# A change to a kernel

A Trainium2 kernel in raw Bass. Each change is traced through the code before it is run; then its result is given, and at the end why.

## The inputs

From the reference program:

~~~python
kernel_name = 'mk_early_fusion_d2_tok_img1024_r4_f647a9'
~~~

The reference program's inputs, by name, type and shape:

~~~text
x: float32 [32, 3, 128, 128]
txt: float32 [32, 32, 256]
L0_tok_Wp: float32 [256, 768]
L0_tok_b: float32 [256]
L0_attn_w_down_q: float32 [128, 256]
L0_attn_w_down_kv: float32 [128, 256]
L0_attn_w_up_q: float32 [1024, 128]
L0_attn_w_up_k: float32 [1024, 128]
L0_attn_w_up_v: float32 [1024, 128]
L0_attn_w_out: float32 [256, 1024]
L0_attn_ln_scale: float32 [256]
L0_attn_ln_bias: float32 [256]
L0_ffn_ln1_g: float32 [256]
L0_ffn_ln1_b: float32 [256]
L0_ffn_ln2_g: float32 [256]
L0_ffn_ln2_b: float32 [256]
L0_ffn_Wq: float32 [256, 256]
L0_ffn_bq: float32 [256]
L0_ffn_Wk: float32 [256, 256]
L0_ffn_bk: float32 [256]
L0_ffn_Wv: float32 [256, 256]
L0_ffn_bv: float32 [256]
L0_ffn_Wp: float32 [256, 256]
L0_ffn_bp: float32 [256]
L0_ffn_gate_W: float32 [256, 8]
L0_ffn_gate_b: float32 [8]
L0_ffn_exp_W1: float32 [8, 256, 1024]
L0_ffn_exp_b1: float32 [8, 1024]
L0_ffn_exp_W2: float32 [8, 1024, 256]
L0_ffn_exp_b2: float32 [8, 256]
L1_attn_Wqkvg: float32 [1024, 256]
L1_attn_bqkvg: float32 [1024]
L1_attn_wave_frequency: float32 [16]
L1_attn_wave_damping: float32 [16]
L1_attn_wave_phase: float32 [16]
L1_attn_field_coupling: float32 [16, 16]
L1_attn_Wout: float32 [256, 256]
L1_attn_bout: float32 [256]
L1_ffn_w_gate: int32 [768, 256]
L1_ffn_w_up: int32 [768, 256]
L1_ffn_w_down: int32 [256, 768]
~~~

## The kernel

This version passes the check below. Parts that the changes do not touch are left out, as marked.

~~~python
from contextlib import ExitStack
import numpy as np
import concourse.bass as bass
from concourse import mybir
F32 = mybir.dt.float32
BF16 = mybir.dt.bfloat16
I32 = mybir.dt.int32
U32 = mybir.dt.uint32
ALU = mybir.AluOpType
ACT = mybir.ActivationFunctionType
AX_X = mybir.AxisListType.X
P = 128
# ... lines 13 to 17 left out
KD = D // P
GB = 4
G = B // GB
GT = GB * T
PATCH = 768
KP = PATCH // P
NH = 16
DH = 64
NCH = NH // 2
DM = 16
# ... lines 28 to 62 left out
class Ring:
# ... lines 64 to 69 left out
    def before(self, g, m, at_end=False):
# ... lines 71 to 73 left out
    def bank(self, m):
        return self.banks[m % self.n]
    def wait_free(self, eng, g, m, at_end=False):
        eng.wait_ge(self.drained[m % self.n], self.before(g, m, at_end))
    def wait_drained(self, eng, g, m):
        eng.wait_ge(self.drained[m % self.n], self.before(g, m) + 1)
    def wait_filled(self, eng, g, m, at_end=False):
        if m < 0 and isinstance(g, int) and g == 0:
            return
        eng.wait_ge(self.filled[m % self.n], self.before(g, m, at_end) + 1)
    def fill(self, ins, m):
        ins.then_inc(self.filled[m % self.n], 1)
    def drain(self, ins, m):
        ins.then_inc(self.drained[m % self.n], 1)
    def end(self):
        return [x + (self.per_group // self.n) * self.groups for x in self.base]
def program(nc, a, out, upto=9):
    top = ExitStack()
    with top:
# ... lines 93 to 99 left out
        def ring(first, n, per_group, gap=None, late=2, groups=G):
# ... lines 101 to 110 left out
        hnT = big.take([P, KD, G, GT])
# ... lines 112 to 128 left out
        def ln_vector_stats(src, g, l):
            if not (isinstance(l, int) and l == 0):
                nc.vector.wait_ge(ln_mean, l)
            nc.vector.sem_inc(ln_turn, 1)
# ... lines 133 to 135 left out
        def ln_vector_mean(v, l):
# ... lines 137 to 140 left out
            v.sem_inc(ln_turn, 1)
# ... lines 142 to 172 left out
        def ln_pool_add(pool, add, g, l):
# ... lines 174 to 176 left out
            else:
                pool.sem_inc(ln_added, 1)
        def ln_tensor(pe, r, g, l, m, at_end=False):
            pe.wait_ge(ln_row, l + 1)
            for k in range(KD):
# ... lines 182 to 185 left out
                r.fill(last, m + k)
        def ln_scalar(act, r, g, l, m, which, dst_g, at_end=False):
            if not (isinstance(l, int) and l == 0):
                act.wait_ge(ln_stored, 16 * l)
            for k in range(KD):
# ... lines 191 to 196 left out
                r.drain(ins, m + k)
                act.wait_ge(r.drained[(m + k) % r.n], r.before(g, m + k, at_end) + 1)
                act.sem_inc(ln_out, 1)
            act.dma_start(hnT[:, :, dst_g, :], lnT[:]).then_inc(ln_stored, 16)
# ... lines 201 to 210 left out
        w = {n: work1.take(s) for n, s in (
            ("wdq", [P, KD, P]), ("wdkv", [P, KD, P]), ("wuq", [P, HID]), ("wuqs", [P, HID]),
# ... lines 213 to 215 left out
        cq = work1.take([P, GT])
        ckv = work1.take([P, GT])
# ... lines 218 to 224 left out
        with ExitStack() as ph:
# ... lines 226 to 236 left out
            with block:
                @block.sync
                def _(sp):
                    sp.dma_start(wpT, a["wpT"]).then_inc(wp_loaded, 16)
                    sp.dma_start(patches[:, 0], a["patches"][0]).then_inc(x_loaded[0], 16)
                    for dst, src in ((posb, "pos2"), (tokb, "tokb"), (ident, "ident"), (gb, "gb")):
                        sp.dma_start(dst, a[src]).then_inc(const_ready, 16)
# ... lines 244 to 253 left out
                def _(pe):
                    def embed(i, s):
                        g = 2 * i + s
                        pe.wait_ge(x_loaded[s % 2], 16 * (i + s // 2) + 16)
                        for p in range(2):
                            re.wait_free(pe, g, p)
                            for k in range(KP):
                                last = nc.tensor.matmul(re.bank(p)[:, 0:D], patches[:, s % 2, k, p * P:(p + 1) * P],
                                                        wpT[:, k, :], start=(k == 0), stop=(k == KP - 1))
# ... lines 263 to 273 stand in the diff
                        pair(i, True)
                    pair(LAST, False)
                @block.vector
                def _(v):
                    def rows_in(g):
                        for p in range(2):
                            re.wait_filled(v, g, p)
# ... lines 281 to 284 left out
                            re.drain(last, p)
# ... lines 286 to 288 left out
                    def pair(i, more):
                        for s in range(2):
                            g = 2 * i + s
                            if s == 0 or more:
                                rows_in(g + 1)
                            ln_vector_rows(v, h, True, g, g, rn, 0)
                            if s == 0 or more:
# ... lines 296 to 309 left out
                def _(pool):
                    def turn(g, more):
                        if more:
# ... lines 313 to 329 left out
        def attention_vector_max(v, rs, seq, g, n):
            rs.wait_filled(v, g, n)
            sc = rs.bank(n)[0:T, 0:GT].rearrange("p (b k) -> p b k", b=GB)
            nc.vector.tensor_reduce(mx[:, n % RING, :], sc, AX_X, ALU.max, negate=True).then_inc(att_max, 1)
        def attention_scalar_exp(act, rs, rt, seq, g, n):
            s = n % RING
            act.wait_ge(att_max, seq(g, n) + 1)
            rt.wait_filled(act, g, n - RING)
            for b in range(GB):
                last = nc.scalar.activation(prob[:, s, b, :], rs.bank(n)[0:T, b * T:(b + 1) * T], ACT.Exp,
                                            bias=mx[:, s, b:b + 1])
            rs.drain(last, n)
        def attention_vector_sum(v, rs, seq, g, n):
            s = n % RING
            rs.wait_drained(v, g, n)
            nc.vector.tensor_reduce(sm[:, s, :], prob[:, s], AX_X, ALU.add).then_inc(att_sum, 1)
            v.wait_ge(att_sum, seq(g, n) + 1)
            nc.vector.reciprocal(inv[:, s, :], sm[:, s, :]).then_inc(att_inv, 1)
        def attention_pool_norm(pool, seq, g, n):
            s = n % RING
            pool.wait_ge(att_inv, seq(g, n) + 1)
            nc.gpsimd.tensor_tensor(prob[:, s], prob[:, s], inv[:, s, :].unsqueeze(2).broadcast_to([T, GB, T]),
                                    ALU.mult).then_inc(att_norm, 1)
        def attention_tensor_T(pe, rt, seq, g, n):
            s = n % RING
            pe.wait_ge(att_norm, seq(g, n) + 1)
            rt.wait_free(pe, g, n)
            for b in range(GB):
                last = nc.tensor.transpose(rt.bank(n)[0:T, b * T:(b + 1) * T], prob[:, s, b, :], ident[0:T, 0:T])
            rt.fill(last, n)
        def attention_scalar_T(act, rt, seq, g, n, pair):
            rt.wait_filled(act, g, n)
            pair((n - RING) // 2)
            nc.scalar.activation(probT[:, n % RING, :], rt.bank(n)[0:T, 0:GT], ACT.Copy).then_inc(att_T, 1)
            act.wait_ge(att_T, seq(g, n) + 1)
            act.sem_inc(rt.drained[n % rt.n], 1)
# ... lines 366 to 372 left out
        with ExitStack() as ph:
            down, q_rot, k_rot, o_cols, z_made = (
                sem(n) for n in ("down", "q_rot", "k_rot", "o_cols", "z_made"))
# ... lines 376 to 383 left out
                count[bank] -= N_START // 2
            rs = ring(2, 2, NH)
            rt = ring(4, 1, NH)
            ro = ring(5, 1, GB)
            rv = ring(6, 2, NCH)
            def start_items(g, first):
                return (ra, 0, 0) if first else (rp, g - 1, START_M)
# ... lines 391 to 399 stand in the diff
            with block:
                @block.sync
                def _(sp):
                    for n in wB:
                        sp.dma_start(wB[n][:], a[n]).then_inc(wB_loaded, 16)
                    sp.dma_start(bB[:], a["bB"]).then_inc(wB_loaded, 16)
                    sp.wait_ge(wB_loaded, 16 * len(wB) + 16)
                @block.tensor
                def _(pe):
                    def proj(g, c, i, first):
                        r_, gg, m = proj_item(g, c, i, first)
                        r_.wait_free(pe, gg, m)
                        lhsT = w[("wuq", "wuqs", "wuk", "wuks")[i]][:, c * P:(c + 1) * P]
                        r_.fill(nc.tensor.matmul(r_.bank(m)[:, 0:GT], lhsT, (cq, cq, ckv, ckv)[i][:],
                                                 start=True, stop=True), m)
                    def scores(g, n):
                        c, hh = n // 2, n % 2
                        if hh == 0:
                            pe.wait_ge(q_rot, NCH * g + c + 1)
                            pe.wait_ge(k_rot, NCH * g + c + 1)
                        rs.wait_free(pe, g, n)
                        for b in range(GB):
                            cols = slice(b * T, (b + 1) * T)
                            last = nc.tensor.matmul(rs.bank(n)[0:T, cols], qrot[:, c % 2, cols],
                                                    krot[:, c % 2, hh, cols], start=True, stop=True)
                        rs.fill(last, n)
                    def values(g, c):
                        rv.wait_free(pe, g, c)
                        pe.wait_ge(att_T, seq(g, 2 * c + 1) + 1)
                        for hh in range(2):
                            n = 2 * c + hh
                            for b in range(GB):
                                last = nc.tensor.matmul(
                                    rv.bank(c)[hh * DH:(hh + 1) * DH, b * T:(b + 1) * T],
# ... lines 434 to 461 stand in the diff
                        if 0 <= n - LAV < NH and (n - LAV) % 2 == 1:
                            values(g, (n - LAV) // 2)
                    def output(g, b):
                        pe.wait_ge(o_cols, NCH * g + NCH)
                        ro.wait_free(pe, g, b)
                        for c in range(NCH):
# ... lines 468 to 493 stand in the diff
                    body(G - 1, True, False)
                    for b in range(GB):
                        output(G - 1, b)
                    ln_tensor(pe, rp, G - 1, 2 * G - 1, START_M)
                @block.vector
                def _(v):
                    def rope(g, c, i, first):
                        prod = (qprod, kprod)[i]
                        if not (first and c == 0):
                            v.wait_ge((q_rot, k_rot)[i], NCH * g + c)
                        for j, table in enumerate((("ropeCq", "ropeSq"), ("ropeC", "ropeS"))[i]):
                            r_, gg, m = proj_item(g, c, 2 * i + j, first)
                            r_.wait_filled(v, gg, m)
                            ins = nc.vector.tensor_tensor(
                                prod[:, j, :].rearrange("p (b t) -> p b t", b=GB),
                                r_.bank(m)[:, 0:GT].rearrange("p (b t) -> p b t", b=GB),
                                w[table][:].unsqueeze(1).broadcast_to([P, GB, T]), ALU.mult)
                            r_.drain(ins, m)
                        if i == 1:
                            for j in range(2):
                                r_, gg, m = proj_item(g, c, 2 * i + j, first)
                                r_.wait_drained(v, gg, m)
                            if not (first and c < 2):
                                rs.wait_filled(v, g, 2 * (c - 2) + 1)
                            for hh in range(2):
                                rows = slice(hh * DH, (hh + 1) * DH)
# ... lines 520 to 530 stand in the diff
                        if b == GB - 1:
# ... lines 532 to 557 stand in the diff
                    body(G - 1, True, False)
                    for b in range(GB):
                        output(G - 1, b)
                    l = 2 * G - 1
                    ln_vector_stats(h, G - 1, l)
                    ln_vector_mean(v, l)
                    ln_vector_rows(v, h, True, G - 1, l, rp, LN_M)
                @block.gpsimd
                def _(pool):
                    def add_q(g, c, first):
                        for j in range(2):
                            r_, gg, m = proj_item(g, c, j, first)
                            r_.wait_drained(pool, gg, m)
                        if not (first and c < 2):
# ... lines 572 to 580 stand in the diff
                                add_q(g, n // 2 + 2, False)
                            if norm and n == 7:
# ... lines 583 to 592 stand in the diff
                    body(G - 1, True, False)
                    ln_pool_rstd(pool, 2 * G - 1)
                    ln_pool_add(pool, False, G - 1, 2 * G - 1)
                @block.scalar
                def _(act):
                    def lagging(g, n):
                        if 0 <= n - LT < NH:
                            attention_scalar_T(act, rt, seq, g, n - LT, lambda c: rv.wait_filled(act, g, c))
                        if 0 <= n - LAV < NH and (n - LAV) % 2 == 1:
                            c = (n - LAV) // 2
                            rv.wait_filled(act, g, c)
# ... lines 604 to 625 stand in the diff
                                ln_scalar(act, rp, g, G + g - 1, LN_M, 1, g - 1)
                            if norm and n == LAV + 1:
# ... lines 628 to 641 stand in the diff
                    body(G - 1, True, False)
                    ln_scalar(act, rp, G - 1, 2 * G - 1, START_M, 1, G - 1)
                    act.wait_ge(ln_stored, 16 * 2 * G)
        if upto < 2:
            final(nc, sem, h, out)
            return
        rank = perm.take([T, G, GB, TOPK])
# ... lines 649 to 656 left out
        with ExitStack() as ph:
# ... lines 658 to 662 left out
            V2 = work.take([T, GB, NCH, 2, 2 * DM])
# ... lines 664 to 695 left out
            OUT_M, OUT_LAST = START_M + N_START, START_M
# ... lines 697 to 700 left out
            rs = ring(2, 2, NH)
            rt = ring(4, 2, NH)
            rv = ring(6, 2, NCH)
            def start_items(g, first):
                return (ra, 0, 0) if first else (rp, g - 1, START_M)
# ... lines 706 to 716 left out
            with block:
                @block.sync
                def _(sp):
# ... lines 720 to 733 left out
                    sp.sem_inc(zz_stored, 1)
                    sp.dma_start(slab, hnT[:, :, 0, :]).then_inc(slab_loaded, 16)
                    sp.wait_ge(projected, 1)
                    sp.dma_start(slab, hnT[:, :, 1, :]).then_inc(slab_loaded, 16)
                    with sp.Fori(1, G - 1) as g:
                        after(g - 1)
                        sp.wait_ge(projected, g + 1)
                        sp.dma_start(slab, hnT[:, :, g + 1, :]).then_inc(slab_loaded, 16)
# ... lines 742 to 746 left out
                def _(pe):
                    def scores(g, n):
                        pe.wait_ge(kmasked, NH * g + n + 1)
                        rs.wait_free(pe, g, n)
                        nc.tensor.matmul(rs.bank(n)[0:T, 0:GT], identb, causalb.rearrange("p b k -> p (b k)"),
                                         start=True, stop=False)
                        for b in range(GB):
                            cols = slice(b * T, (b + 1) * T)
                            last = nc.tensor.matmul(rs.bank(n)[0:T, cols], qT[:, n // HC, cols],
                                                    kmask[:, n % 2, cols], start=False, stop=(b == GB - 1))
                        rs.fill(last, n)
                    def values(g, j):
                        m = 2 * j // HC
                        if 2 * j % HC == 0:
                            rv.wait_free(pe, g, pair_item(j))
                        pe.wait_ge(att_T, seq2(g, 2 * j + 1) + 1)
                        quad = (j % (HC // 2)) * 2 * DM
                        for b in range(GB):
                            for hh in range(2):
                                n = 2 * j + hh
                                last = nc.tensor.matmul(
                                    rv.banks[m][quad:quad + 2 * DM, b * T:(b + 1) * T], V2[:, b, j, hh, :],
                                    probT[:, n % RING, b * T:(b + 1) * T], start=(hh == 0), stop=(hh == 1))
                        rv.fill(last, pair_item(j))
                    def gate(g, last_):
                        pe.wait_ge(ln_out, 2 * norm_index(g) + 2)
                        _, gg, m0 = norm_items(g, last_)
                        m = m0 + 2
                        rp.wait_free(pe, gg, m)
# ... lines 776 to 780 left out
                        rp.fill(last, m)
                    def prefix(g, last_):
                        pe.wait_ge(gate_oh, g + 1)
                        _, gg, m0 = norm_items(g, last_)
                        m = m0 + 3
                        rp.wait_free(pe, gg, m)
                        cols = ohs.rearrange("p b e -> p (b e)")
                        nc.tensor.matmul(rp.bank(m)[0:T, 0:GB * E], c2["tri"], cols, start=True, stop=True)
                        rp.fill(nc.tensor.matmul(rp.bank(m)[0:T, GB * E:2 * GB * E], ones, cols, start=True, stop=True), m)
                    def lagging(g, n):
                        if 0 <= n - LT < NH:
                            attention_tensor_T(pe, rt, seq2, g, n - LT)
                        if 0 <= n - LAV < NH and (n - LAV) % 2 == 1:
                            values(g, (n - LAV) // 2)
                    def start(g, first, between):
                        r_, gg, m0 = start_items(g, first)
                        pe.wait_ge(slab_loaded, 16 * g + 16)
                        for m in range(4):
                            r_.wait_free(pe, gg, m0 + m)
# ... lines 800 to 803 left out
                            r_.fill(last, m0 + m)
                            between(m)
                        for j in range(2):
                            r_.wait_free(pe, gg, m0 + 4 + j)
# ... lines 808 to 813 left out
                            r_.fill(last, m0 + 4 + j)
                        r_.wait_filled(pe, gg, m0 + 5)
                        pe.sem_inc(projected, 1)
                        pe.wait_ge(q_ready, KD * g + KD)
                        scores(g, 0)
                    def body(g, norm, more):
                        for n in range(NH):
                            if norm and n == LN2_STEP:
                                ln_tensor(pe, rp, g, norm_index(g - 1), LN_M)
                            if norm and n == GATE1_STEP:
                                gate(g - 1, False)
                            if norm and n == GATE2_STEP:
                                prefix(g - 1, False)
                            if n + 1 < NH:
                                scores(g, n + 1)
                            lagging(g, n)
                        if more:
                            start(g + 1, False, lambda k: lagging(g, NH + k))
                        else:
                            for k in range(4):
                                lagging(g, NH + k)
                        pe.wait_ge(y_cols, KD * g + KD)
                        m0 = OUT_M if more else OUT_LAST
                        for j in range(2):
                            m = m0 + j
# ... lines 839 to 845 left out
                            rp.fill(last, m)
# ... lines 847 to 857 left out
                def _(v):
                    def mask_keys(g, n):
                        if n % HC == 0:
                            v.wait_ge(k_ready, KD * g + n // HC + 1)
                        if not (n < 2 and isinstance(g, int) and g == 0):
                            rs.wait_filled(v, g, n - 2)
                        nc.vector.tensor_scalar(kmask[:, n % 2, :], kT[:, n // HC, :], c2["hmask"][:, n % HC:n % HC + 1],
                                                None, ALU.mult).then_inc(kmasked, 1)
                    def gate_top(g, last_):
                        _, gg, m0 = norm_items(g, last_)
                        m = m0 + 2
                        rp.wait_filled(v, gg, m)
                        rp.drain(nc.vector.tensor_tensor(
                            lg, rp.bank(m)[0:T, 0:GB * E].rearrange("p (b e) -> p b e", b=GB),
                            c2["gateb"].unsqueeze(1).broadcast_to([T, GB, E]), ALU.add), m)
                        rp.wait_drained(v, gg, m)
                        v.sem_inc(ln_turn, 1)
# ... lines 875 to 878 left out
                        v.sem_inc(ln_turn, 1)
# ... lines 880 to 895 left out
                    def gate_place(g, last_):
# ... lines 897 to 900 left out
                        _, gg, m0 = norm_items(g, last_)
                        m = m0 + 3
                        rp.wait_filled(v, gg, m)
# ... lines 904 to 909 left out
                        rp.drain(nc.vector.tensor_tensor(
                            rk, rp.bank(m)[0:T, 0:GB * E].rearrange("p (b e) -> p b e", b=GB), base, ALU.add), m)
                        rp.wait_drained(v, gg, m)
# ... lines 913 to 922 left out
                        v.sem_inc(pos_ready, 1)
                    def start(g):
                        mask_keys(g, 0)
                        mask_keys(g, 1)
                        attention_vector_max(v, rs, seq2, g, 0)
                    def body(g, norm, more):
                        for n in range(NH):
                            if norm and n == 1:
                                ln_vector_stats(xres, g - 1, norm_index(g - 1))
                            if norm and n == 2:
                                ln_vector_mean(v, norm_index(g - 1))
                            if norm and n == 4:
# ... lines 935 to 938 left out
                            if n + 1 < NH:
                                attention_vector_max(v, rs, seq2, g, n + 1)
                            attention_vector_sum(v, rs, seq2, g, n)
                            if norm and n == GATE1_STEP:
                                gate_top(g - 1, False)
                            if norm and n == GATE2_STEP:
                                gate_place(g - 1, False)
                        if more:
                            start(g + 1)
                        v.wait_ge(bp_added, g + 1)
                        m0 = OUT_M if more else OUT_LAST
                        for j in range(2):
                            m = m0 + j
                            rp.wait_filled(v, g, m)
                            rows = xres[:, g, 2 * j:2 * j + 2, :]
                            rp.drain(nc.vector.tensor_tensor(
                                rows, rows, rp.bank(m)[0:T, :].rearrange("p (b d) -> p b d", b=2), ALU.add), m)
                        for j in range(2):
                            rp.wait_drained(v, g, m0 + j)
                    nc.vector.memset(zeros_i, 0.0).then_inc(t2, 1)
                    nc.vector.memset(V2, 0.0)
# ... lines 960 to 978 left out
                def _(pool):
                    def scatter(g):
                        pool.wait_ge(pos_ready, g + 1)
                        pool.sem_inc(dma_turn, 1)
# ... lines 983 to 988 left out
                        pool.sem_inc(places_free, 1)
                    def body(g, norm):
                        nc.gpsimd.tensor_tensor(xres[:, g], xres[:, g], c2["bpb"].unsqueeze(1).broadcast_to([T, GB, D]),
                                                ALU.add).then_inc(bp_added, 1)
                        for n in range(NH):
                            if norm and n == 3:
                                ln_pool_rstd(pool, norm_index(g - 1))
                            attention_pool_norm(pool, seq2, g, n)
                            if norm and n == 7:
                                ln_pool_add(pool, True, g - 1, norm_index(g - 1))
                        if norm:
# ... lines 1000 to 1002 left out
                    pool.sem_inc(places_free, 1)
# ... lines 1004 to 1010 left out
                def _(act):
                    def pair(g):
                        def wait(c):
                            if c >= 0:
                                rv.wait_filled(act, g, pair_item(c))
                            elif not (isinstance(g, int) and g == 0):
                                rv.wait_filled(act, g - 1, pair_item(c + NCH))
                        return wait
                    def lagging(g, n):
                        if 0 <= n - LT < NH:
                            attention_scalar_T(act, rt, seq2, g, n - LT, pair(g))
                        if 0 <= n - LAV < NH and (n - LAV) % HC == HC - 1:
                            m = (n - LAV) // HC
                            rv.wait_filled(act, g, pair_item(n_pairs * m + n_pairs - 1))
                            nc.scalar.activation(yT[:, m, :], rv.banks[m][:, 0:GT], ACT.Identity,
                                                 bias=bB[:, 2, m:m + 1]).then_inc(rv.drained[m], n_pairs)
                            act.wait_ge(rv.drained[m], rv.before(g, m) + n_pairs)
                            act.sem_inc(y_cols, 1)
                    def start(g, first, between):
                        r_, gg, m0 = start_items(g, first)
                        if not first:
                            rs.wait_filled(act, g - 1, NH - 1)
                        for m in range(4):
                            dst, done, bias = (qT, q_ready, bB[:, 0, m % 2:m % 2 + 1]) if m < 2 else (
                                kT, k_ready, bB[:, 1, m % 2:m % 2 + 1])
                            r_.wait_filled(act, gg, m0 + m)
                            r_.drain(nc.scalar.activation(dst[:, m % 2, :], r_.bank(m)[:, 0:GT], ACT.Identity, bias=bias), m)
                            r_.wait_drained(act, gg, m0 + m)
                            act.sem_inc(done, 1)
                            between(m)
                        for j in range(2):
                            r_.wait_filled(act, gg, m0 + 4 + j)
                            src = r_.bank(4 + j)[0:T, :].rearrange("p (b n h d) -> p b n h d", b=2, n=NCH, h=2)
                            for bb in range(2):
                                for hh in range(2):
                                    last = nc.scalar.activation(
                                        V2[:, 2 * j + bb, :, hh, hh * DM:(hh + 1) * DM], src[:, bb, :, hh, :], ACT.Copy)
                            r_.drain(last, 4 + j)
                        attention_scalar_exp(act, rs, rt, seq2, g, 0)
                    def body(g, norm, more):
                        for n in range(NH):
                            if norm and n == LN2_STEP:
                                ln_scalar(act, rp, g, norm_index(g - 1), LN_M, 2, g - 1)
                            if norm and n == GATE1_STEP + 1:
                                act.wait_ge(gate_gap, g)
                                nc.scalar.activation(ew, gap, ACT.Exp).then_inc(gate_exp, 1)
                            if n + 1 < NH:
                                attention_scalar_exp(act, rs, rt, seq2, g, n + 1)
                            lagging(g, n)
# ... lines 1060 to 1119 left out
        with block:
# ... lines 1121 to 1150 left out
            def _(pool):
                def gather(i, s):
# ... lines 1153 to 1155 left out
                    pool.sem_inc(dma_turn, 1)
# ... lines 1157 to 1165 left out
            def _(pe):
# ... lines 1167 to 1173 left out
                def hidden(i, s):
                    pe.wait_ge(xT_ready, AHEAD * i + s + 1)
                    pe.sem_inc(load_turn, 1)
# ... lines 1177 to 1194 left out
                def result(i, s):
# ... lines 1196 to 1198 left out
                    pe.sem_inc(load_turn, 1)
# ... lines 1200 to 1224 left out
            def _(v):
# ... lines 1226 to 1260 left out
                def add_b1(i, s):
# ... lines 1262 to 1265 left out
                    for f in range(2):
                        m = 2 * s + f
                        r1.wait_filled(v, i, m)
                        r1.drain(vec.tensor_tensor(mid[:, s % 2, f * 512:(f + 1) * 512], r1.bank(m)[:, 0:512],
                                                   b1[:, bass.ds(e, 1), f * 512:(f + 1) * 512], ALU.add), m)
                def midT_out(i, s):
# ... lines 1272 to 1275 left out
                    rm.drain(vec.tensor_copy(midT[:, s % 2, 4:8, :].rearrange("p k t -> p (k t)"), rm.bank(m)[:, 0:512]), m)
                def add_b2(i, s):
# ... lines 1278 to 1281 left out
                    r2.drain(vec.tensor_tensor(yt[:, s % 2, :], r2.bank(s)[:, 0:D], b2[:, bass.ds(e, 1), :], ALU.add), s)
                    v.wait_ge(r2.drained[s % 2], r2.before(i, s) + 1)
                    v.sem_inc(y_ready, 1)
# ... lines 1285 to 1298 left out
            def _(act):
                def rows_out(i, s):
# ... lines 1301 to 1306 left out
                    rx.drain(last, s)
                    act.wait_ge(rx.drained[s % 2], rx.before(i, s) + 1)
                    act.sem_inc(xT_ready, 1)
# ... lines 1310 to 1314 left out
                def midT_out(i, s):
# ... lines 1316 to 1319 left out
                    rm.drain(nc.scalar.activation(midT[:, s % 2, 0:4, :].rearrange("p k t -> p (k t)"),
# ... lines 1321 to 1352 left out
        def gather(pool, g):
            pool.wait_ge(pg_ready, g + 1)
            pool.sem_inc(dma_turn, 1)
# ... lines 1356 to 1387 left out
        with block:
# ... lines 1389 to 1392 left out
            def _(sp):
                for dst, n in loads:
                    sp.dma_start(dst, a[n]).then_inc(w4_loaded, 16)
                for g in range(G):
                    sp.dma_start(h[:, g].rearrange("p b d -> p (b d)"), h_d[g]).then_inc(h_back, 16)
                for dst, n in raws:
                    sp.dma_start(dst.bitcast(I32), a[n]).then_inc(raw_loaded, 16)
# ... lines 1400 to 1510 left out
        class Norm:
# ... lines 1512 to 1519 left out
            def vector_stats(self, v, g):
                v.sem_inc(ln_turn, 1)
# ... lines 1522 to 1527 left out
                v.sem_inc(ln_turn, 1)
# ... lines 1529 to 1554 left out
            def scalar_out(self, act, g):
                for k in range(KD):
                    self.r.wait_filled(act, g, k)
                    self.r.drain(nc.scalar.activation(self.dst[:, k, :], self.r.bank(k)[:, 0:GT], ACT.Copy), k)
# ... lines 1559 to 1561 left out
        first = Norm("first", ring(6, 1, 2), slab)
        second = Norm("second", ring(7, 1, 2), lnT)
        block = nc.Block()
        with block:
            @block.sync
            def _(sp):
                def store(g):
                    second.r.wait_drained(sp, g, KD - 1)
                    sp.dma_start(hnT[:, :, g, :], lnT).then_inc(hn_stored, 16)
# ... lines 1571 to 1648 left out
            def _(v):
# ... lines 1650 to 1660 left out
                def keys_values(g):
                    for b in range(GB):
# ... lines 1663 to 1665 left out
                        rb.drain(vec.tensor_tensor(kv[:, b, :], rb.bank(b)[0:T, 0:512], bias4[:, D:3 * D], ALU.add), b)
# ... lines 1667 to 1678 left out
                def turn(g, head, ahead, more, tail):
# ... lines 1680 to 1688 left out
                    for k in range(KD):
# ... lines 1690 to 1692 left out
                        rc.drain(vec.tensor_tensor(f[:, k, :], qg[:, k, :], rc.bank(4 + k)[:, 0:GT], ALU.mult), 4 + k)
# ... lines 1694 to 1700 left out
                    for j in range(2):
                        rc.wait_filled(v, g, 6 + j)
                        rows = h[:, g, 2 * j:2 * j + 2, :]
                        rc.drain(vec.tensor_tensor(rows, rows, rc.bank(6 + j)[0:T, :].rearrange("p (b d) -> p b d", b=2),
# ... lines 1705 to 1724 left out
            def _(act):
                def slab_out(g):
                    first.scalar_out(act, g)
                    act.sem_inc(slab_ready, 1)
# ... lines 1729 to 1736 left out
                def queries(g):
                    if not is0(g):
                        act.wait_ge(qg_ready, g)
                    for k in range(KD):
# ... lines 1741 to 1744 left out
                        rb.drain(nc.scalar.activation(rq[:, k, :], src, ACT.Relu, bias=biasqg[:, k:k + 1]), m)
                    for k in range(KD):
                        m = 6 + k
                        rb.wait_filled(act, g, m)
                        rb.drain(nc.scalar.activation(gq[:, k, :], rb.bank(m)[:, 0:GT], ACT.Sigmoid,
                                                      bias=biasqg[:, 2 + k:3 + k]), m)
                    for m in range(4, 8):
                        rb.wait_drained(act, g, m)
                        act.sem_inc(q_parts, 1)
                def turn(g, head, tail):
                    if head:
                        slab_out(g + 1)
                    for k in range(2):
                        rc.wait_filled(act, g, k)
                        rc.drain(nc.scalar.activation(
                            conv.rearrange("p b (j d) -> p b j d", d=DM)[:, :, k * HC:(k + 1) * HC, :],
                            rc.bank(k)[0:T, :].rearrange("p (j b d) -> p b j d", j=HC, b=GB), ACT.Copy), k)
                    for k in range(KD):
                        rc.wait_filled(act, g, 2 + k)
                        rc.drain(nc.scalar.activation(convT[:, k, :], rc.bank(2 + k)[:, 0:GT], ACT.Copy), 2 + k)
# ... lines 1765 to 1819 left out
        with block:
            @block.tensor
            def _(pe):
# ... lines 1823 to 1832 left out
                def down(i, s):
                    g = 2 * i + s
                    pe.wait_ge(hid_ready, KF * g + KF)
                    for j in range(2):
                        m = 2 * (s % 2) + j
                        gg = i + s // 2
                        rd.wait_free(pe, gg, m)
# ... lines 1840 to 1855 left out
            def _(act):
                with act.Fori(0, G) as g:
                    for c in range(KF):
# ... lines 1859 to 1864 left out
                        ru.drain(nc.scalar.activation(sg[:, c % 2, :], ru.bank(m)[:, 0:GT], ACT.Silu), m)
            @block.vector
            def _(v):
                def mul(i, s):
# ... lines 1869 to 1871 left out
                    for c in range(KF):
# ... lines 1873 to 1875 left out
                        ru.drain(nc.vector.tensor_tensor(hid[:, s % 2, c, :], sg[:, c % 2, :], ru.bank(m)[:, 0:GT],
                                                         ALU.mult), m)
                        v.wait_ge(ru.drained[m % 4], ru.before(g, m) + 1)
                        v.sem_inc(hid_ready, 1)
                def add(i, s):
                    g = 2 * i + s
                    for j in range(2):
# ... lines 1883 to 1885 left out
                        rd.drain(nc.vector.tensor_tensor(rows, rows, rd.bank(m)[0:T, :].rearrange("p (b d) -> p b d", b=2),
# ... lines 1887 to 1889 left out
                    v.sem_inc(rows_ready, 1)
# ... lines 1891 to 2001 left out
~~~

## The check

Each version is built for the chip and then run in the instruction-level simulator with its race detector on. The run must end, and the outputs must be finite and agree with the reference within bounds. A version can fail by a data race, a semaphore race, a deadlock, NaN or inf, wrong values, a read of memory that it has not written, or a refusal by the build. The simulator fills memory that was never written with NaN and refuses most reads of bytes that still belong to an earlier tile.

## Change 1, to the kernel above

~~~diff
--- before.py
+++ after.py
@@ -263,11 +263,12 @@
                             re.fill(last, p)
                     def pair(i, more):
                         for s in range(2):
-                            if s == 0 or more:
-                                embed(i, s + 1)
+                            if more:
+                                embed(i, s + 2)
                             ln_tensor(pe, rn, 2 * i + s, 2 * i + s, 0)
                     pe.wait_ge(wp_loaded, 16)
                     embed(0, 0)
+                    embed(0, 1)
                     pe.wait_ge(const_ready, 80)
                     pair(0, True)
                     with pe.Fori(1, LAST) as i:
@@ -391,9 +392,15 @@
             def proj_item(g, c, i, first):
                 if c < 2:
                     r_, gg, m0 = start_items(g, first)
-                    return r_, gg, m0 + 2 + 4 * c + i
+                    return r_, gg, m0 + (2, 2 + 4 + GB)[c] + i
                 m = 4 * (c - 2) + i
                 return rp, g, m if m < LN_M else m + 2
+            def v_item(g, f, b, first):
+                r_, gg, m0 = start_items(g, first)
+                return r_, gg, m0 + (6, 10 + GB)[f] + b
+            START_AT = {13: "down", 14: "chunk0", 15: "V0", 16: "chunk1", 17: "V1", 19: "V2"}
+            V_PARTS = {"V0": [(0, 0), (0, 1)], "V1": [(0, 2), (0, 3)], "V2": [(1, b) for b in range(GB)]}
+            TAIL = 4
             def seq(g, n):
                 return NH * g + n
             block = nc.Block()
@@ -434,28 +441,25 @@
                                     V[:, b, n * DH:(n + 1) * DH], probT[:, n % RING, b * T:(b + 1) * T],
                                     start=True, stop=True)
                         rv.fill(last, c)
-                    def start(g, first, between):
+                    def start(g, first, part):
                         r_, gg, m0 = start_items(g, first)
-                        for j, name in enumerate(("wdq", "wdkv")):
-                            r_.wait_free(pe, gg, m0 + j)
-                            for k in range(KD):
-                                last = nc.tensor.matmul(r_.bank(m0 + j)[:, 0:GT], w[name][:, k, :], hnT[:, k, g, :],
-                                                        start=(k == 0), stop=(k == KD - 1))
-                            r_.fill(last, m0 + j)
-                        between(0)
-                        pe.wait_ge(down, 2 * g + 2)
-                        for c in range(2):
+                        if part == "down":
+                            for j, name in enumerate(("wdq", "wdkv")):
+                                r_.wait_free(pe, gg, m0 + j)
+                                for k in range(KD):
+                                    last = nc.tensor.matmul(r_.bank(m0 + j)[:, 0:GT], w[name][:, k, :], hnT[:, k, g, :],
+                                                            start=(k == 0), stop=(k == KD - 1))
+                                r_.fill(last, m0 + j)
+                        elif part[:5] == "chunk":
+                            pe.wait_ge(down, 2 * g + 2)
                             for i in range(4):
-                                proj(g, c, i, first)
-                            between(1 + c)
-                        between(3)
-                        for b in range(GB):
-                            for f in range(2):
-                                m = m0 + 10 + 2 * b + f
+                                proj(g, int(part[5]), i, first)
+                        else:
+                            for f, b in V_PARTS[part]:
+                                r_, gg, m = v_item(g, f, b, first)
                                 r_.wait_free(pe, gg, m)
                                 r_.fill(nc.tensor.matmul(r_.bank(m)[0:T, 0:512], ckv[:, b * T:(b + 1) * T],
                                                          w["wuv"][:, f * 512:(f + 1) * 512], start=True, stop=True), m)
-                        scores(g, 0)
                     def lagging(g, n):
                         if 0 <= n - LT < NH:
                             attention_tensor_T(pe, rt, seq, g, n - LT)
@@ -468,26 +472,31 @@
                             last = nc.tensor.matmul(ro.bank(b)[0:T, 0:D], oT[:, c, b * T:(b + 1) * T], w["woT"][:, c, :],
                                                     start=(c == 0), stop=(c == NCH - 1))
                         ro.fill(last, b)
+                    def steps_end(g, n, more):
+                        lagging(g, n)
+                        if more and n in START_AT:
+                            start(g + 1, False, START_AT[n])
                     def body(g, norm, more):
                         for n in range(NH):
                             if n == LN_STEP and norm:
                                 ln_tensor(pe, rp, g, G + g - 1, LN_M)
                             if n + 1 < NH:
                                 scores(g, n + 1)
-                            if n < GB and norm:
-                                output(g - 1, n)
                             if n // 2 + 2 < NCH:
                                 for i in range(2):
                                     proj(g, n // 2 + 2, 2 * (n % 2) + i, False)
-                            lagging(g, n)
+                            if n < GB and norm:
+                                output(g - 1, n)
+                            steps_end(g, n, more)
+                        for n in range(NH, NH + TAIL):
+                            steps_end(g, n, more)
                         if more:
-                            start(g + 1, False, lambda k: lagging(g, NH + k))
-                        else:
-                            for k in range(4):
-                                lagging(g, NH + k)
+                            scores(g + 1, 0)
                     pe.wait_ge(w1_loaded, 16 * len(w))
                     pe.wait_ge(z_made, 1)
-                    start(0, True, lambda k: None)
+                    for part in START_AT.values():
+                        start(0, True, part)
+                    scores(0, 0)
                     body(0, False, True)
                     with pe.Fori(1, G - 1) as g:
                         body(g, True, True)
@@ -520,11 +529,6 @@
                                 last = nc.vector.tensor_tensor(krot[rows, c % 2, hh, :], kprod[rows, 0, :],
                                                                kprod[rows, 1, :], ALU.add)
                             last.then_inc(k_rot, 1)
-                    def start(g, first):
-                        for c in range(2):
-                            for i in range(2):
-                                rope(g, c, i, first)
-                        attention_vector_max(v, rs, seq, g, 0)
                     def output(g, b):
                         ro.wait_filled(v, g, b)
                         ro.drain(nc.vector.tensor_tensor(h[:, g, b, :], h[:, g, b, :], ro.bank(b)[0:T, 0:D], ALU.add), b)
@@ -532,26 +536,33 @@
                             ro.wait_drained(v, g, b)
                     def body(g, norm, more):
                         for n in range(NH):
-                            if norm and n == 5:
+                            if norm and n == 6:
                                 ln_vector_stats(h, g - 1, G + g - 1)
-                            if norm and n == 6:
+                            if norm and n == 7:
                                 ln_vector_mean(v, G + g - 1)
                             if norm and n == 9:
                                 ln_vector_rows(v, h, True, g - 1, G + g - 1, rp, LN_M)
+                            if 0 < n <= GB and norm:
+                                output(g - 1, n - 1)
                             if n + 1 < NH:
                                 attention_vector_max(v, rs, seq, g, n + 1)
                             if n // 2 + 2 < NCH:
                                 rope(g, n // 2 + 2, n % 2, False)
+                            elif n >= 14 and more:
+                                rope(g + 1, 0, n % 2, False)
                             attention_vector_sum(v, rs, seq, g, n)
-                            if n < GB and norm:
-                                output(g - 1, n)
                         if more:
-                            start(g + 1, False)
+                            for i in range(2):
+                                rope(g + 1, 1, i, False)
+                            attention_vector_max(v, rs, seq, g + 1, 0)
                     nc.vector.memset(krot[:], 0.0).then_inc(z_made, 1)
                     v.wait_ge(z_made, 1)
                     v.wait_ge(w1_loaded, 16 * len(w))
                     v.wait_ge(ln_added, G)
-                    start(0, True)
+                    for c in range(2):
+                        for i in range(2):
+                            rope(0, c, i, True)
+                    attention_vector_max(v, rs, seq, 0, 0)
                     body(0, False, True)
                     with v.Fori(1, G - 1) as g:
                         body(g, True, True)
@@ -572,9 +583,6 @@
                             rs.wait_filled(pool, g, 2 * (c - 2) + 1)
                         nc.gpsimd.tensor_tensor(qrot[:, c % 2, :], qprod[:, 0, :], qprod[:, 1, :],
                                                 ALU.add).then_inc(q_rot, 1)
-                    def start(g, first):
-                        add_q(g, 0, first)
-                        add_q(g, 1, first)
                     def body(g, norm, more):
                         for n in range(NH):
                             if n % 2 == 0 and n // 2 + 2 < NCH:
@@ -583,10 +591,13 @@
                                 ln_pool_rstd(pool, G + g - 1)
                             if norm and n == 11:
                                 ln_pool_add(pool, False, g - 1, G + g - 1)
+                            if n == 15 and more:
+                                add_q(g + 1, 0, False)
                             attention_pool_norm(pool, seq, g, n)
                         if more:
-                            start(g + 1, False)
-                    start(0, True)
+                            add_q(g + 1, 1, False)
+                    add_q(0, 0, True)
+                    add_q(0, 1, True)
                     body(0, False, True)
                     with pool.Fori(1, G - 1) as g:
                         body(g, True, True)
@@ -604,22 +615,24 @@
                             rv.drain(nc.scalar.activation(oT[:, c, :], rv.bank(c)[:, 0:GT], ACT.Copy), c)
                             rv.wait_drained(act, g, c)
                             act.sem_inc(o_cols, 1)
-                    def start(g, first, between):
+                    def start(g, first, part):
                         r_, gg, m0 = start_items(g, first)
-                        for j, dst in enumerate((cq, ckv)):
-                            r_.wait_filled(act, gg, m0 + j)
-                            r_.drain(nc.scalar.activation(dst[:], r_.bank(m0 + j)[:, 0:GT], ACT.Copy), m0 + j)
-                            r_.wait_drained(act, gg, m0 + j)
-                            act.sem_inc(down, 1)
-                        for k in range(4):
-                            between(k)
-                        for b in range(GB):
-                            for f in range(2):
-                                m = m0 + 10 + 2 * b + f
+                        if part == "down":
+                            for j, dst in enumerate((cq, ckv)):
+                                r_.wait_filled(act, gg, m0 + j)
+                                r_.drain(nc.scalar.activation(dst[:], r_.bank(m0 + j)[:, 0:GT], ACT.Copy), m0 + j)
+                                r_.wait_drained(act, gg, m0 + j)
+                                act.sem_inc(down, 1)
+                        elif part in V_PARTS:
+                            for f, b in V_PARTS[part]:
+                                r_, gg, m = v_item(g, f, b, first)
                                 r_.wait_filled(act, gg, m)
                                 r_.drain(nc.scalar.activation(V[:, b, f * 512:(f + 1) * 512],
                                                               r_.bank(m)[0:T, 0:512], ACT.Copy), m)
-                        attention_scalar_exp(act, rs, rt, seq, g, 0)
+                    def steps_end(g, n, more):
+                        lagging(g, n)
+                        if more and n in START_AT:
+                            start(g + 1, False, START_AT[n])
                     def body(g, norm, more):
                         for n in range(NH):
                             if norm and n == LN_STEP:
@@ -628,14 +641,15 @@
                                 ro.wait_filled(act, g - 1, GB - 1)
                             if n + 1 < NH:
                                 attention_scalar_exp(act, rs, rt, seq, g, n + 1)
-                            lagging(g, n)
+                            steps_end(g, n, more)
+                        for n in range(NH, NH + TAIL):
+                            steps_end(g, n, more)
                         if more:
-                            start(g + 1, False, lambda k: lagging(g, NH + k))
-                        else:
-                            for k in range(4):
-                                lagging(g, NH + k)
+                            attention_scalar_exp(act, rs, rt, seq, g + 1, 0)
                     act.wait_ge(w1_loaded, 16 * len(w))
-                    start(0, True, lambda k: None)
+                    for part in START_AT.values():
+                        start(0, True, part)
+                    attention_scalar_exp(act, rs, rt, seq, 0, 0)
                     body(0, False, True)
                     with act.Fori(1, G - 1) as g:
                         body(g, True, True)
~~~

### Trace

1. Hunks in order.
- Hunk 1 (embedding, tensor queue): `embed(i, s + 2)` under `if more` replaces `embed(i, s + 1)`, and an extra `embed(0, 1)` precedes the constants wait. Touches `patches` slots, `x_loaded`, ring `re`.
- Hunk 2: `proj_item` gives chunk `c` the offset `(2, 2 + 4 + GB)[c] + i`; new `v_item`, `START_AT`, `V_PARTS`, `TAIL`.
- Hunk 3 (tensor): `start` is split into parts; V items are numbered by `v_item`; `scores(g, 0)` leaves `start`.
- Hunk 4 (tensor body): `steps_end` runs `lagging` and then a part; `output` moves after `proj`; the tail has 4 steps; the prologue issues every part in dictionary order.
- Hunks 5 and 6 (vector): `start` goes; `rope(g + 1, 0, ...)` runs at n = 14 and 15, `rope(g + 1, 1, ...)` after the loop; `output` and two of the norm steps move.
- Hunks 7 and 8 (pool): `add_q(g + 1, 0)` at n = 15, `add_q(g + 1, 1)` after the loop.
- Hunks 9 and 10 (scalar): `start` in parts, `steps_end`, and a tail like the tensor queue's.

2. Embedding, indices. For `embed(i, s + 2)`, g = 2i + s + 2. The wait is `x_loaded[s % 2]` at `16 * (i + s // 2) + 16`. For `embed(0, 2)` that is slot 0 at 32; for `embed(0, 3)`, slot 1 at 32. Group 2 is the second load of slot 0 and group 3 the second of slot 1, so these agree. With i = 1, `embed(1, 2)` gives g = 4, slot 0 at 48, the third load. `pair(LAST, False)` embeds nothing, and the last pair with `more` has already embedded 2·LAST and 2·LAST + 1. Each group is embedded once.

3. Embedding, order. Could `embed(0, 2)` ahead of `ln_tensor` of group 0 block the queue? If `re` has two banks, it needs group 1 drained. The vector queue runs `rows_in(g + 1)` before `ln_vector_rows` of g, so group 1 is drained without any result of `ln_tensor(0)`. `embed(0, 3)` needs group 2 drained; `rows_in(2)` stands after `ln_vector_rows` of group 0, whose tensor part is already issued. That suspicion closes at `rows_in(g + 1)`. The sync lines that reload `patches` are left out, so their pacing is not judged.

4. Attention prologue, numbering. With `first` true, `start_items` returns `(ra, 0, 0)`, so m0 = 0. GB is 4.
- "down": items 0, 1.
- chunk 0: `m0 + 2 + i`, items 2 to 5.
- V with f = 0: `m0 + 6 + b`, items 6 to 9.
- chunk 1: `2 + 4 + GB` = 10, items 10 to 13.
- V with f = 1: `10 + GB` = 14, items 14 to 17.
All eighteen numbers are distinct and cover 0 to 17, which matches the earlier 2 + 8 + 8 count.

5. Prologue, issue order on the tensor queue. `for part in START_AT.values(): start(0, True, part)` walks `{13: "down", 14: "chunk0", 15: "V0", 16: "chunk1", 17: "V1", 19: "V2"}`. `V_PARTS["V0"]` is `[(0, 0), (0, 1)]`, items 6 and 7. `V_PARTS["V1"]` is `[(0, 2), (0, 3)]`, items 8 and 9. The issue order is therefore 0, 1, 2–5, 6, 7, then 10–13, then 8, 9, then 14–17. Items 8 and 9 come after 10 to 13, although their numbers are lower. Does the ring tolerate this?

6. Ring arithmetic. `wait_free` waits `drained[m % n]` to reach `before(g, m)`, and `wait_drained` waits for `before(g, m) + 1`. The body of `before` is left out, but `end` is `base + (per_group // n) * groups`, and a filled or drained item is one increment on its bank. So the count before item m on its bank is base + m // n plus whole groups. The line `count[bank] -= N_START // 2` points to two banks for the start items, so n = 2 for `ra`.

7. Walk of `drained[0]`, relative to its base.
- item 0 waits for 0; scalar "down" drains it: 1.
- item 2 waits for 1; `rope(0, 0, 0, True)` drains it: 2.
- item 4 waits for 2; `rope(0, 0, 1, True)` drains it: 3.
- item 6 waits for 3; scalar "V0" drains it: 4.
- item 10 waits for 10 // 2 = 5. The only items filled on bank 0 so far are 0, 2, 4 and 6, so the count cannot pass 4.
The fifth increment would be the drain of item 8, in the scalar's "V1". That drain waits for item 8's fill, which the tensor queue issues only in "V1", after "chunk1".

8. Could another engine supply the missing increment?
- Scalar: it runs down, V0, nothing for "chunk1" (`start` has no scalar branch for it), then "V1". There `r_.wait_filled(act, gg, m)` with m = 8 needs `filled[0]` at 5, and the fills are four. It stops.
- Vector: after chunk 0 it runs `rope(0, 1, 0, True)`, whose `wait_filled` for item 10 needs `filled[0]` at 6. It stops.
- Pool: `add_q(0, 0, True)` waits only for items 2 and 3, and passes; `add_q(0, 1, True)` then waits for drains of items 10 and 11. It never drains a ring item itself.
No printed queue can move `drained[0]` from 4 to 5. The tensor queue stays at `r_.wait_free(pe, gg, m)` inside `proj(0, 1, 0, True)`.

9. Would a different bank count for `ra` save it? With n = 1, item 10 would need ten drains and only eight items exist. With n = 4, item 10 is on bank 2, needs 10 // 4 = 2 drains, and items 2 and 6 supply them; item 11 is similar; item 12 on bank 0 needs 3, and only 0 and 4 are drained, because 8 is missing. It stops there too. In later groups `rp` has the same ordering, 10 before 8, so the fault recurs in `body`.

10. Could something fail before that point? In the prologue up to item 7, every reuse follows a drain: item 6 is written after item 4's drain at count 3, and the scalar reads it after its fill. `cq` and `ckv` are read after `pe.wait_ge(down, 2 * g + 2)`, and `V` has not been read yet. The Trainium skill says engines synchronize only through semaphores, and here the semaphores are in place; what is wrong is that one wait has no increment left to meet it.

11. Remaining places, briefly. Moving `output` after `proj` on the tensor queue matches the vector's `output(g - 1, n - 1)` one step later. `add_q(g + 1, 0)` at n = 15 waits for drains that `rope(g + 1, 0, 0)` makes at vector step 14. The operand forms are those of the old lines, so no new legality question arises. None of these is reached.

12. Weighing. The embedding change closes on the printed lines if `re` has two banks, the reload of `patches` apart. The ring's numbering puts chunk 1 after all four f = 0 V items, while `START_AT` issues it between the two halves of them. The tensor queue waits for the drain of an item it fills only later, with no dependence on schedule, in the first prologue of the attention phase. The forecast is a deadlock.

Verdict before the run: it deadlocks (chance of passing: 3 in 100).

### Result

The version deadlocked.

~~~text
DeadlockException: Deadlock detected!
simulate(): machine quiescent with 54 timeline(s) still parked — deadlock:
  core 0 I-2206: parked on SemWait { wait: SyncWait { sync_type: semaphore, id: 100, ant_name: Some("filled0"), wait_mode: sem_ge_imm, wait_value: Some(14), wait_reg: None }, receive_overhead_ns: 7 }
  core 0 I-3128: parked on SemWait { wait: SyncWait { sync_type: semaphore, id: 108, ant_name: Some("drained0"), wait_mode: sem_ge_imm, wait_value: Some(14), wait_reg: None }, receive_overhead_ns: 8 }
  core 0 I-3480: parked on SemWait { wait: SyncWait { sync_type: semaphore, id: 100, ant_name: Some("filled0"), wait_mode: sem_ge_imm, wait_value: Some(13), wait_reg: None }, receive_overhead_ns: 8 }
[cut]
~~~

## Trying a fix

Steps 5 to 8 found it. With a base of 8, `filled0` at 14 is the vector's item 10, `drained0` at 14 the pool's, `filled0` at 13 the scalar's item 8; the tensor's line is likely cut. Renumbering by issue order mends prologue and `body` without moving parts.

~~~diff
--- before.py
+++ after.py
@@ -393,10 +393,10 @@
                 if c < 2:
                     r_, gg, m0 = start_items(g, first)
-                    return r_, gg, m0 + (2, 2 + 4 + GB)[c] + i
+                    return r_, gg, m0 + (2, 8)[c] + i
                 m = 4 * (c - 2) + i
                 return rp, g, m if m < LN_M else m + 2
             def v_item(g, f, b, first):
                 r_, gg, m0 = start_items(g, first)
-                return r_, gg, m0 + (6, 10 + GB)[f] + b
+                return r_, gg, m0 + (6 + 4 * (b // 2), 10 + GB)[f] + b
             START_AT = {13: "down", 14: "chunk0", 15: "V0", 16: "chunk1", 17: "V1", 19: "V2"}
             V_PARTS = {"V0": [(0, 0), (0, 1)], "V1": [(0, 2), (0, 3)], "V2": [(1, b) for b in range(GB)]}
~~~

The parts now take items 0, 1, 2–5, 6–7, 8–11, 12–13 and 14–17 in issue order, still eighteen with the same bank parity, so each wait counts only earlier fills and drains. Vector, pool and scalar follow through the same helpers. The remaining risk is a second fault in the loop body, hidden so far: the tail's cross-engine waits and the overwriting of `V` while `values` still reads it. Both close on the printed lines if `LAV` is at most 4. Chance of passing: 85 in 100.

The patched version passed the check.

The run confirms that the prologue and the loop body complete with the new numbers; nothing was run on a chip. The patch cures the fault: item numbers now follow issue order, and `START_AT` and `V_PARTS` stay, so no part of the change is given up and no wait is added. Later groups on `rp` use the same two helpers, so no other printed place needs mending. The forecast rests on `LAV`, a left-out value; for the tail's waits it also rests on `LT`, `RING` and the rings' construction, which are left out too.

## Why change 1 failed

A ring wait counts increments on a bank, and it finds the count from the group and the item's number, not from the order of issue: `wait_free` waits for `before(g, m)`. The numbers on a bank therefore have to rise in the order in which the tensor queue fills them. Before the change, one `start` numbered and issued chunk 0, chunk 1 and then the V items in the same order. A chip would hang too: the Trainium skill, in "Debugging Trainium Hangs", names unsatisfiable semaphore waits as a cause of hangs.

The trace in hindsight. The forecast of a deadlock was right. Steps 5 to 8 decided it, and they hold.

The printed waits agree with step 8 and support the two banks that step 6 inferred from `count[bank] -= N_START // 2`, the ring's construction being left out.

Step 9's remark that `rp` repeats the fault in later groups was not reached by the failing run; the patched version, which renumbers both rings, passed. Step 3 left the pacing of the `patches` reload to omitted lines. The patched version keeps the embedding change and passed, so the check found no fault there.

To carry over. When ring items are split into parts and issued in a new order, check that item numbers on each bank rise in the order in which the tensor queue fills them, because a wait that counts drains by item number cannot be met by an item issued later.
